# A change to a kernel

A Trainium2 kernel in raw Bass. Each change is traced through the code before it is run; then its result is given, and at the end why.

## The inputs

From the reference program:

~~~python
kernel_name = 'mk_decoder_preln_d1_seqx_r2_2f8133'
~~~

The reference program's inputs, by name, type and shape:

~~~text
x: float32 [32, 256, 512]
ctx_1024: float32 [32, 256, 512]
L0_xattn_w_sim: float32 [1536]
L0_xattn_b_sim: float32 [1]
L0_xattn_W_qv: float32 [2048, 512]
L0_xattn_b_qv: float32 [512]
L0_ffn_W_r: float32 [512, 512]
L0_ffn_W_k: float32 [512, 512]
L0_ffn_W_v: float32 [512, 512]
L0_ffn_mu_r: float32 [512]
L0_ffn_mu_k: float32 [512]
~~~

## The kernel

This version passes the check below. Parts that the changes do not touch are left out, as marked.

~~~python
from contextlib import ExitStack
import concourse.bass as bass
from concourse import mybir
ACT = mybir.ActivationFunctionType
ALU = mybir.AluOpType
AX = mybir.AxisListType
F32 = mybir.dt.float32
F32R = mybir.dt.float32r
P = 128
B, S, D = 32, 256, 512
H = 16
HD = D // H
TT = S // P
C = D // P
G = C
R = H // G
# ... lines 17 to 35 stand in the diff
    at = [f for f, _ in fills].index(name)
    through = [LATE[stage] - (n <= at) for n, (_, stage) in enumerate(fills)]
    if isinstance(i, int):
        return SETUP_FILLS + sum(min(max(i - late, 0), B) for late in through)
    return i * len(fills) + (SETUP_FILLS - sum(through))
def build(nc, x, ctx_in, w_sim, b_sim, w_qv, b_qv, w_r, w_k, w_v, mu_r, mu_k, out):
    with ExitStack() as stack:
        def sb(name, shape, dt=F32):
            return stack.enter_context(nc.sbuf_tensor(name, shape, dt))
        def sem(name):
            return stack.enter_context(nc.semaphore(name))
        ident = sb("ident", [P, P])
# ... lines 48 to 54 left out
        mu = {"xk": sb("mu_k_col", [P, C]), "xr": sb("mu_r_col", [P, C])}
        one_less_mu = {"xk": sb("one_less_mu_k", [P, C]), "xr": sb("one_less_mu_r", [P, C])}
        wqv1 = sb("wqv1", [P, C, D])
        wqv4 = sb("wqv4", [P, C, D])
        wqv2 = [sb(f"wqv2_{h}", [P, C, D], F32R) for h in ("hi", "lo")]
        wqv3 = [sb(f"wqv3_{h}", [P, C, D], F32R) for h in ("hi", "lo")]
        wT = {n: [sb(f"{n}_{h}", [P, C, D], F32R) for h in ("hi", "lo")] for n in ("wrT", "wkT", "wvT")}
        ctx_sb = sb("ctx_sb", [P, TT, D])
        xn = sb("xn", [P, TT, D + HD])
        x1 = sb("x1", [P, TT, D])
        x1b = sb("x1b", [P, TT, D])
# ... lines 66 to 72 stand in the diff
        tmp = [sb(f"tmp{n}", [P, D]) for n in range(2)]
        eTf = sb("eTf", [P, C, S])
        eT = [sb(f"eT_{h}", [P, C, S], F32R) for h in ("hi", "lo")]
        xT = [sb(f"xT_{h}", [P, C, S], F32R) for h in ("hi", "lo")]
        yT = sb("yT", [P, C, S + 1])
        area_c = sb("area_c", [P, 2 * C * S], F32R)
# ... lines 79 to 85 left out
        cT, kaT, ewT, ehT = (pair(t, C, S) for t in (area_c, area_k, area_e, area_e))
        xrT, hqT, xkT = (pair(t, C, S) for t in (area_x, area_x, area_m))
        c_rows = pair(area_m, TT, D)
        aT = pair(area_c, TT, S, step=TT * S)
        weff = [pair((area_c, area_k)[c // 2], 1, D, base=(c % 2) * D) for c in range(C)]
# ... lines 91 to 95 left out
        e_w1 = sb("e_w1", [P, TT])
        neg_max = sb("neg_max", [P, TT])
        a_sum = sb("a_sum", [P, TT])
# ... lines 99 to 104 left out
        hc = sb("hc", [P, C])
        ps = {n: stack.enter_context(nc.psum_tensor(n, [P, D], F32)) for n in BANKS}
        ps_scores = stack.enter_context(nc.psum_tensor("ps_scores", [P, R, D], F32))
        filled = {n: sem(f"filled_{n}") for n in BANKS}
        drained = {n: sem(f"drained_{n}") for n in BANKS}
        x_loaded, ctx_loaded, x1_loaded, out_stored = map(sem, ("x_loaded", "ctx_loaded", "x1_loaded", "out_stored"))
        small_loaded, w_turned, w_split, wqv_loaded = map(sem, ("small_loaded", "w_turned", "w_split", "wqv_loaded"))
        stage_loaded = [sem(f"stage_loaded_{n}") for n in range(4)]
        w_hi, consts_ready, ident_zero, mu_less, yT_zero = map(
            sem, ("w_hi", "consts_ready", "ident_zero", "mu_less", "yT_zero"))
        stats_done = {n: sem(f"stats_done_{n}") for n in "xey"}
        moments_done = {n: sem(f"moments_done_{n}") for n in "xey"}
        var_done = {n: sem(f"var_done_{n}") for n in "xey"}
        rstd_done = {n: sem(f"rstd_done_{n}") for n in "xey"}
        normed = {n: sem(f"normed_{n}") for n in "xey"}
# ... lines 120 to 133 stand in the diff
        ub_max_ready, batt_ready, ub_rsum_ready, hc_ready = map(
            sem, ("ub_max_ready", "batt_ready", "ub_rsum_ready", "hc_ready"))
        def wait(eng, semaphore, value):
            if not isinstance(value, int) or value > 0:
                eng.wait_ge(semaphore, value)
        def wait_filled(eng, name, i):
            eng.wait_ge(filled[BANK[name]], fill_number(name, i))
        def wait_drained(eng, name, i):
            eng.wait_ge(drained[BANK[name]], fill_number(name, i))
        def stages(i):
# ... lines 144 to 156 stand in the diff
            first = max(LATE.values())
            last = B - 1 + min(LATE.values())
            for i in range(min(LATE.values()), first):
                step(i, stages(i))
            with eng.Fori(first, last + 1) as i:
                step(i, set(LATE))
# ... lines 163 to 168 left out
        def wait_stage_free(eng):
            eng.wait_ge(w_turned, 3)
            eng.wait_ge(w_split, len(staged) - 6)
        block = stack.enter_context(nc.Block())
        @block.sync
        def _(sp):
# ... lines 175 to 179 left out
            for n, (name, h) in enumerate(staged):
                if n >= len(stage):
                    sp.wait_ge(w_turned, (n - len(stage)) // 2 + 1)
                src = wqv[int(name[-1]) - 1, h] if name in ("wqv2", "wqv3") else \
                    dram[name].rearrange("(h c p) d -> h p c d", h=2, p=P)[h]
                sp.dma_start(stage[n % len(stage)][:], src).then_inc(stage_loaded[n % len(stage)], 16)
                if n == 3:
                    sp.dma_start(ctx_sb[:], cv[0]).then_inc(ctx_loaded, 16)
            for h in range(2):
                sp.dma_start(wqv1[:, 2 * h:2 * h + 2, :], wqv[0, h]).then_inc(wqv_loaded, 16)
# ... lines 190 to 195 stand in the diff
                    wait(sp, normed["e"], TT * n)
                    wait(sp, x1b_ready, n)
                    sp.dma_start(x1[:], xv[n]).then_inc(x1_loaded, 16)
                if "xa" in on and not (isinstance(m, int) and m == B - 1):
                    sp.wait_ge(ctx_split, m + 1)
                    sp.dma_start(ctx_sb[:], cv[m + 1]).then_inc(ctx_loaded, 16)
                if "ffn" in on:
# ... lines 203 to 212 stand in the diff
        def _(pool):
            pool.memset(ident[:], 0.0).then_inc(ident_zero, 1)
            pool.memset(neg_half[:], -0.5).then_inc(consts_ready, 1)
            pool.memset(neg_shift[:], -SHIFT).then_inc(consts_ready, 1)
            pool.memset(xn[:, :, D:], 1.0).then_inc(consts_ready, 1)
            pool.memset(yT[:, :, 0:1], 0.0).then_inc(consts_ready, 1)
# ... lines 219 to 237 left out
            def mask(n, g):
                pool.wait_ge(probs_ready, G * n + g + 1)
                pool.sem_inc(pool_passed, 1)
                for k in range(TT):
                    diag = probs[:, :, 2 * k * P:(2 * k + 1) * P]
                    last = pool.affine_select(out=diag, in_=diag, compare_op=ALU.is_ge, fill=0.0, base=0,
                                              pattern=[[0, R], [1, P]], channel_multiplier=-1)
                last.then_inc(probs_masked, 1)
            def add_out(i, l, t):
                wait_drained(pool, f"v{t}", i)
# ... lines 248 to 253 stand in the diff
                        wait_stage_free(pool)
                    else:
                        wait_drained(pool, "h0", i - 1)
                        wait_drained(pool, "h1", i - 1)
                    for t in range(TT):
# ... lines 259 to 267 stand in the diff
                        wait_filled(pool, "k1", i)
                    pool.sem_inc(pool_passed, 1)
                    for t in range(TT):
                        last = pool.tensor_scalar(c_rows[0][:, t, :], ctx_sb[:, t, :], 1.0, 0.0, ALU.mult, ALU.add)
                    last.then_inc(ctx_hi, 1)
                    pool.wait_ge(ctx_hi, m + 1)
                    for t in range(TT):
# ... lines 275 to 290 stand in the diff
                    root("y", m)
            steps(pool, step)
        @block.scalar
        def _(act):
            def copy(dst, src):
                return act.activation(dst, src, ACT.Copy)
            done = 0
            for n, name in enumerate(("wkT", "wrT", "wvT")):
                for kc in range(C):
                    bank = BANKS[kc]
                    act.wait_ge(filled[bank], n + 1)
                    act.activation(wT[name][0][:, kc, :], ps[bank][:], ACT.Copy,
                                   scale=0.5 if name == "wvT" else 1.0).then_inc(w_hi, 1)
            for n in range(6, len(staged)):
                name, h = staged[n]
                dst = (wqv2 if name == "wqv2" else wqv3)[0]
# ... lines 307 to 312 stand in the diff
                    wait_filled(act, f"pv{g - 1}", n)
                elif not isinstance(n, int) or n > 0:
                    wait_filled(act, f"pv{G - 1}", n - 1)
                act.activation(probs[:], ps_scores[:, :, 0:3 * P], ACT.Exp, bias=neg_shift[:], scale=SCALE)\
                    .then_inc(probs_ready, 1)
# ... lines 318 to 393 stand in the diff
            n_hi = 0
            for n, name in enumerate(("wkT", "wrT", "wvT")):
                for kc in range(C):
                    bank = BANKS[kc]
                    n_hi += 1
                    dve.wait_ge(w_hi, n_hi)
                    dve.scalar_tensor_tensor(wT[name][1][:, kc, :], ps[bank][:], 0.5 if name == "wvT" else 1.0,
                                             wT[name][0][:, kc, :].bitcast(F32), ALU.mult, ALU.subtract)\
# ... lines 402 to 415 left out
            def psum_lo(name, dst, done, per, b, i):
                for h in range(2):
                    bank = BANK[f"{name}{h}"]
                    dve.wait_ge(done, per * b + h + 1)
                    dve.tensor_tensor(dst[1][:, 2 * h:2 * h + 2, :], half(ps[bank][:]),
                                      dst[0][:, 2 * h:2 * h + 2, :].bitcast(F32), ALU.subtract)\
                        .then_inc(drained[bank], 1)
# ... lines 423 to 429 stand in the diff
                for t in range(TT):
                    dve.bn_stats(stats[n][:, t, :], src[:, t, :]).then_inc(stats_done[n], 1)
                dve.wait_ge(stats_done[n], TT * (b + 1))
                dve.sem_inc(dve_passed, 1)
                for t in range(TT):
                    dve.bn_aggr(moments[n][:, t, :], stats[n][:, t, :]).then_inc(moments_done[n], 1)
                dve.wait_ge(moments_done[n], TT * (b + 1))
                dve.tensor_scalar(var[n][:], moments[n][:, :, 1], EPS, None, ALU.add).then_inc(var_done[n], 1)
            def normalise(n, dst, src, b):
                dve.wait_ge(rstd_done[n], b + 1)
# ... lines 440 to 460 stand in the diff
                dve.wait_ge(den_ready, G * n + g + 1)
# ... lines 462 to 505 stand in the diff
                    dve.wait_ge(e_w1_ready, TT * (m + 1))
                    dve.scalar_tensor_tensor(u[:], neg_max[:], -1.0, e_w1[:], ALU.mult, ALU.add).then_inc(u_ready, 1)
                    dve.wait_ge(a_rsum_ready, m + 1)
# ... lines 509 to 531 stand in the diff
                        .then_inc(ub_max_ready, 1)
                    wait_drained(dve, "ub", i)
                    dve.reciprocal(ub_rsum[:], ub_sum[:]).then_inc(ub_rsum_ready, 1)
                    wait_tmp(dve, "hc", i)
                    dve.wait_ge(ub_rsum_ready, m + 1)
                    for c in range(C):
# ... lines 538 to 583 stand in the diff
                    for t in range(TT):
                        dve.tensor_tensor_reduce(tmp[t][:], e[:, t, :], w1_row[:], 1.0, b_sim_col[:], ALU.mult,
                                                 ALU.add, e_w1[:, t:t + 1]).then_inc(e_w1_ready, 1)
                if "xa" in on:
                    wait(dve, out_stored, 16 * TT * m)
                    for t in range(TT):
# ... lines 590 to 592 left out
                        dve.tensor_tensor(x2[:, t, :], ps[BANK[f"h{t}"]][:], x1b[:, t, :], ALU.add)\
                            .then_inc(drained[BANK[f"h{t}"]], 1)
# ... lines 595 to 602 stand in the diff
            def transpose(dst, src, n=P):
                return pe.transpose(dst, src, ident[:])
            def product(dst, lhs, rhs, start, stop):
                last = None
                for n, (x, w) in enumerate(((0, 0), (0, 1), (1, 0))):
                    last = pe.matmul(dst, lhs[x], rhs[w], start=start and n == 0, stop=stop and n == 2)
                return last
            def claim(name, i):
                pe.wait_ge(drained[BANK[name]], fill_number(name, i) - 1)
                return ps[BANK[name]]
            def parts(pair, *index):
                return [t[index] for t in pair]
# ... lines 615 to 628 left out
            def turn(name, src, i):
                for h in range(2):
                    dst = claim(f"{name}{h}", i)
                    for c in range(2 * h, 2 * h + 2):
                        for t in range(TT):
                            at = (c % 2) * S + t * P
                            last = transpose(dst[:, at:at + P], src(t, c))
                    last.then_inc(filled[BANK[f"{name}{h}"]], 1)
            def scores(n, g):
                if g:
                    pe.wait_ge(probs_ready, G * n + g)
                else:
                    wait(pe, probs_ready, G * n)
                for k in range(TT):
                    q = slice(k * P, S)
                    at = slice(k * S, k * S + S - k * P)
                    for nth, (lhs, rhs) in enumerate(((0, 0), (0, 1), (1, 0))):
                        for r in range(R):
                            rows = slice(r * HD, (r + 1) * HD)
                            last = pe.matmul(ps_scores[:, r, at], xT[lhs][rows, g, k * P:(k + 1) * P],
                                             xT[rhs][rows, g, q], start=nth == 0, stop=nth == 2)
                last.then_inc(scores_ready, 1)
# ... lines 651 to 665 left out
            def tokens_by(name, i, pairs, t):
                dst = claim(name, i)
                todo = [(x, w, c) for x, w in pairs for c in range(C)]
                for n, (x, w, c) in enumerate(todo):
                    last = product(dst[:], parts(x, ALL, c, slice(t * P, (t + 1) * P)), parts(w, ALL, c, ALL),
                                   n == 0, n == len(todo) - 1)
# ... lines 672 to 677 stand in the diff
                if "att" in on:
# ... lines 679 to 693 stand in the diff
                        dst = claim(f"k{h}", i)
                        for d in range(2 * h, 2 * h + 2):
                            for c in range(C):
                                last = product(dst[:, (d % 2) * S:(d % 2 + 1) * S],
# ... lines 698 to 721 stand in the diff
                    for j in range(TT):
                        for t in range(TT):
# ... lines 724 to 742 stand in the diff
                    for h in range(2):
                        dst = claim(f"hq{h}", i)
                        for c in range(2 * h, 2 * h + 2):
                            for j in range(TT):
                                last = product(dst[:, (c % 2) * S:(c % 2 + 1) * S],
                                               parts(c_rows, ALL, j, slice(c * P, (c + 1) * P)),
                                               parts(aT, ALL, j, ALL), j == 0, j == TT - 1)
# ... lines 750 to 773 stand in the diff
            steps(pe, step)
_INS = ["x", "ctx_1024", "L0_xattn_w_sim", "L0_xattn_b_sim", "L0_xattn_W_qv", "L0_xattn_b_qv", "L0_ffn_W_r",
# ... lines 776 to 788 left out
~~~

## The check

Each version is built for the chip and then run in the instruction-level simulator with its race detector on. The run must end, and the outputs must be finite and agree with the reference within bounds. A version can fail by a data race, a semaphore race, a deadlock, NaN or inf, wrong values, a read of memory that it has not written, or a refusal by the build. The simulator fills memory that was never written with NaN and refuses most reads of bytes that still belong to an earlier tile. The race detector takes semaphore waits and drains, with what follows from them, as order. Queue order serves between TensorE's matmuls and transposes, except in the row-tile case below; on another engine it does not order a compute instruction's write after an earlier compute instruction's read, whatever the distance. It also counts as data races, when nothing orders them, two engines on one PSUM bank and 32-partition quadrant, reads included; two matmuls from different row tiles of one tiling mode into one bank and quadrant; and two Pool instructions in which different Q7 cores both read or both write the same 16 partitions, the cores being counted from each operand's start partition. A wait on an engine's compute instruction covers its earlier compute instructions. Most reads of SBUF or PSUM bytes last written under another tensor's name are refused, padding included.

## Change 1, to the kernel above

~~~diff
--- before.py
+++ after.py
@@ -17,19 +17,21 @@
 EPS = 1e-5
 SCALE = HD ** -0.5
 SHIFT = D * SCALE / 2
+MERGE_ORDER = [2, 3, 0, 1]
 LATE = {"pre": -1, "att": 0, "xa": 1, "ffn": 2}
 FILLS = {
-    "T0": [("eT0", "xa"), ("yT0", "ffn"), ("cT0", "xa"), ("sim", "xa"), ("aT", "xa"), ("ub", "xa"),
+    "T0": [("eT0", "xa"), ("cT0", "xa"), ("yT0", "ffn"), ("sim", "xa"), ("aT", "xa"), ("ub", "xa"),
            ("xT0", "pre")],
-    "T1": [("eT1", "xa"), ("yT1", "ffn"), ("cT1", "xa"), ("pv0", "att"), ("pv1", "att"),
+    "T1": [("eT1", "xa"), ("cT1", "xa"), ("yT1", "ffn"), ("pv0", "att"), ("pv1", "att"),
            ("pv2", "att"), ("pv3", "att"), ("xT1", "pre")],
     "D0": [("k0", "ffn"), ("r0", "ffn"), ("r1", "ffn"), ("hq0", "xa"), ("h0", "xa")],
     "D1": [("k1", "ffn"), ("v0", "ffn"), ("v1", "ffn"), ("hq1", "xa"), ("h1", "xa")],
 }
 BANK = {name: bank for bank, fills in FILLS.items() for name, _ in fills}
 BANKS = list(FILLS)
-TMP_USES = [("xk", "ffn", 2), ("ew", "xa", 2), ("xr", "ffn", 2), ("ka", "ffn", 2), ("hc", "xa", C),
-            ("eh", "xa", 2), ("weff", "xa", C), ("e_w1", "att", TT)]
+TMP_USES = [("ew", "xa", "ew", 2, 2), ("xr", "ffn", "xr", 2, 2), ("ka", "ffn", "ka", 2, 2), ("hc", "xa", "hc", C, C),
+            ("weff", "xa", "weff", C // 2, C), ("eh", "xa", "eh", 2, 2), ("weff_rest", "xa", "weff", C, C),
+            ("e_w1", "att", "e_w1", TT, TT)]
 SETUP_FILLS = 3
 def fill_number(name, i):
     fills = FILLS[BANK[name]]
@@ -66,7 +68,7 @@
         e = sb("e", [P, TT, D])
         x2 = sb("x2", [P, TT, D])
         y = sb("y", [P, TT, D])
-        x_in = y
+        x_in = e
         a = sb("a", [P, TT, S])
         probs = sb("probs", [P, R, 3 * P])
         pv_scaled = sb("pv_scaled", [P, TT, R, HD])
@@ -120,14 +122,15 @@
         scores_ready, probs_ready, probs_masked = map(sem, ("scores_ready", "probs_ready", "probs_masked"))
         den_ready, pv_scaled_ready, x1_ready, x1b_ready = map(
             sem, ("den_ready", "pv_scaled_ready", "x1_ready", "x1b_ready"))
-        eT_copied, cT_hi, xT_hi, aT_hi, hqT_hi = map(sem, ("eT_copied", "cT_hi", "xT_hi", "aT_hi", "hqT_hi"))
+        eT_hi, eT_split, cT_hi, xT_hi, aT_hi, hqT_hi = map(
+            sem, ("eT_hi", "eT_split", "cT_hi", "xT_hi", "aT_hi", "hqT_hi"))
         KINDS = ("ew", "xk", "xr", "ka", "eh", "weff")
         f_ready = {n: sem(f"{n}_f") for n in KINDS}
         hi_ready = {n: sem(f"{n}_hi") for n in KINDS}
         split = {n: sem(f"{n}_split") for n in KINDS}
         prev_scaled = {n: sem(f"{n}_prev_scaled") for n in ("xk", "xr")}
         ctx_hi, ctx_split = sem("ctx_hi"), sem("ctx_split")
-        pool_passed, dve_passed = sem("pool_passed"), sem("dve_passed")
+        pool_passed, dve_passed, sp_passed = map(sem, ("pool_passed", "dve_passed", "sp_passed"))
         out_ready = sem("out_ready")
         neg_max_ready, a_exp, a_rsum_ready, a_normed, e_w1_ready, u_ready = map(
             sem, ("neg_max_ready", "a_exp", "a_rsum_ready", "a_normed", "e_w1_ready", "u_ready"))
@@ -144,13 +147,15 @@
             return {n for n, late in LATE.items() if 0 <= i - late < B}
         def wait_tmp(eng, kind, i):
             tmp_used = {**split, "hc": hc_ready, "e_w1": e_w1_ready}
-            at = [k for k, _, _ in TMP_USES].index(kind)
+            at = [use[0] for use in TMP_USES].index(kind)
             for n in range(at - 1, at - 1 - len(TMP_USES), -1):
-                before, stage_name, per = TMP_USES[n]
+                _, stage_name, count, upto, per = TMP_USES[n]
                 j = i - (n < 0)
                 if not isinstance(i, int) or stage_name in stages(j):
-                    eng.wait_ge(tmp_used[before], per * (j - LATE[stage_name] + 1))
+                    eng.wait_ge(tmp_used[count], per * (j - LATE[stage_name]) + upto)
                     return
+        value_of = {n: [t[:] for t in tmp] for n in ("ew", "xr", "ka", "eh")}
+        value_of["xk"] = [y[:, h, :] for h in range(2)]
         def half(bank_ap):
             return bank_ap.rearrange("p (c s) -> p c s", c=2)
         def steps(eng, step):
@@ -190,6 +195,16 @@
                 sp.dma_start(wqv4[:, 2 * h:2 * h + 2, :], wqv[3, h]).then_inc(wqv_loaded, 16)
             def step(i, on):
                 p, n, m, l = i + 1, i, i - 1, i - 2
+                if "pre" in on:
+                    if "xa" in on:
+                        wait_filled(sp, "eT1", i)
+                        sp.sem_inc(sp_passed, 1)
+                        sp.wait_ge(e_w1_ready, TT * (m + 1))
+                    elif p:
+                        sp.wait_ge(normed["x"], TT * p)
+                    else:
+                        wait_stage_free(sp)
+                    sp.dma_start(x_in[:], xv[p]).then_inc(x_loaded, 16)
                 if "att" in on:
                     if isinstance(n, int) and n == 0:
                         wait_stage_free(sp)
@@ -203,10 +218,6 @@
                     for t in range(TT):
                         sp.wait_ge(out_ready, TT * l + t + 1)
                         sp.dma_start(ov[l][:, t], x2[:, t, :]).then_inc(out_stored, 16)
-                if "pre" in on:
-                    if "ffn" not in on:
-                        wait(sp, normed["x"], TT * p)
-                    sp.dma_start(x_in[:], xv[p]).then_inc(x_loaded, 16)
             steps(sp, step)
             sp.wait_ge(out_stored, 16 * TT * B)
         @block.gpsimd
@@ -248,6 +259,8 @@
                 pool.tensor_tensor(x2[:, t, :], x2[:, t, :], y[:, t, :], ALU.add).then_inc(out_ready, 1)
             def step(i, on):
                 p, n, m, l = i + 1, i, i - 1, i - 2
+                if "att" in on:
+                    mask(n, 0)
                 if "xa" in on:
                     pool.wait_ge(x1_ready, G * (m + 1))
                     if isinstance(m, int) and m == 0:
@@ -259,9 +272,13 @@
                         last = pool.tensor_tensor(x1b[:, t, :], x1[:, t, :], b_row[:], ALU.add)
                     last.then_inc(x1b_ready, 1)
                 if "att" in on:
-                    mask(n, 0)
                     mask(n, 1)
                 if "xa" in on:
+                    for h in range(2):
+                        pool.wait_ge(eT_hi, 2 * m + h + 1)
+                        pool.tensor_tensor(eT[1][:, 2 * h:2 * h + 2, :], eTf[:, 2 * h:2 * h + 2, :],
+                                           eT[0][:, 2 * h:2 * h + 2, :].bitcast(F32), ALU.subtract)\
+                            .then_inc(eT_split, 1)
                     pool.wait_ge(ctx_loaded, 16 * (m + 1))
                     wait_filled(pool, "cT1", i)
                     if "ffn" in on:
@@ -275,16 +292,16 @@
                         last = pool.tensor_tensor(c_rows[1][:, t, :], ctx_sb[:, t, :],
                                                   c_rows[0][:, t, :].bitcast(F32), ALU.subtract)
                     last.then_inc(ctx_split, 1)
-                if "ffn" in on:
-                    add_out(i, l, 0)
                 if "att" in on:
                     mask(n, 2)
-                if "ffn" in on:
-                    add_out(i, l, 1)
-                if "att" in on:
-                    mask(n, 3)
                 if "pre" in on:
                     root("x", p)
+                if "ffn" in on:
+                    add_out(i, l, 0)
+                if "att" in on:
+                    mask(n, 3)
+                if "ffn" in on:
+                    add_out(i, l, 1)
                 if "att" in on:
                     root("e", n)
                 if "xa" in on:
@@ -307,6 +324,7 @@
                 wait_staged(act, n)
                 copy(dst[:, 2 * h:2 * h + 2, :], stage[n % len(stage)][:]).then_inc(w_hi, 1)
             act.wait_ge(consts_ready, 5)
+            act.wait_ge(mu_less, 2)
             def exp_scores(n, g):
                 act.wait_ge(scores_ready, G * n + g + 1)
                 if g:
@@ -318,76 +336,90 @@
             def split_hi(kind, dst, b):
                 for h in range(2):
                     act.wait_ge(f_ready[kind], 2 * b + h + 1)
-                    copy(dst[0][:, 2 * h:2 * h + 2, :], half(tmp[h][:])).then_inc(hi_ready[kind], 1)
+                    copy(dst[0][:, 2 * h:2 * h + 2, :], half(value_of[kind][h])).then_inc(hi_ready[kind], 1)
+            def scale_prev(kind):
+                for h in range(2):
+                    for c in range(2 * h, 2 * h + 2):
+                        last = act.activation(half(value_of[kind][h])[:, c % 2, :], yT[:, c, 0:S], ACT.Copy,
+                                              scale=one_less_mu[kind][:, c:c + 1])
+                    last.then_inc(prev_scaled[kind], 1)
             def psum_hi(name, dst, done, i):
                 for h in range(2):
                     wait_filled(act, f"{name}{h}", i)
                     copy(dst[0][:, 2 * h:2 * h + 2, :], half(ps[BANK[f"{name}{h}"]][:])).then_inc(done, 1)
             def step(i, on):
                 p, n, m, l = i + 1, i, i - 1, i - 2
-                if "xa" in on:
-                    for h in range(2):
-                        wait_filled(act, f"eT{h}", i)
-                        src = half(ps[BANK[f"eT{h}"]][:])
-                        copy(eT[0][:, 2 * h:2 * h + 2, :], src)
-                        copy(eTf[:, 2 * h:2 * h + 2, :], src).then_inc(eT_copied, 1)
-                if "att" in on:
-                    exp_scores(n, 0)
-                if "ffn" in on:
-                    for h in range(2):
-                        wait_filled(act, f"yT{h}", i)
-                        copy(yT[:, 2 * h:2 * h + 2, 1:], half(ps[BANK[f"yT{h}"]][:]))\
-                            .then_inc(drained[BANK[f"yT{h}"]], 1)
-                if "xa" in on:
-                    psum_hi("cT", cT, cT_hi, i)
-                if "ffn" in on:
-                    split_hi("xk", xkT, l)
-                if "att" in on:
-                    exp_scores(n, 1)
-                if "xa" in on:
-                    split_hi("ew", ewT, m)
-                if "ffn" in on:
-                    split_hi("xr", xrT, l)
-                    for h in range(2):
-                        wait_filled(act, f"k{h}", i)
-                        act.activation(y[:, h, :], ps[BANK[f"k{h}"]][:], ACT.Relu).then_inc(drained[BANK[f"k{h}"]], 1)
-                if "xa" in on:
-                    wait_filled(act, "sim", i)
-                    act.wait_ge(neg_max_ready, m + 1)
-                    for t in range(TT):
-                        last = act.activation(a[:, t, :], ps["T0"][:, t * S:(t + 1) * S], ACT.Exp,
-                                              bias=neg_max[:, t:t + 1], accum_out=a_sum[:, t:t + 1])
-                        last.then_inc(a_exp if t == 0 else drained[BANK["sim"]], 1)
-                if "ffn" in on:
-                    split_hi("ka", kaT, l)
+                def merged_hi(at):
+                    act.wait_ge(f_ready["weff"], C * m + at + 1)
+                    copy(weff[MERGE_ORDER[at]][0][:, 0, :], tmp[at % 2][:]).then_inc(hi_ready["weff"], 1)
                 def tanh(t):
                     wait_filled(act, f"r{t}", i)
                     act.activation(y[:, t, :], ps[BANK[f"r{t}"]][:], ACT.Tanh, scale=0.5)\
                         .then_inc(drained[BANK[f"r{t}"]], 1)
+                if "xa" in on:
+                    for h in range(2):
+                        wait_filled(act, f"eT{h}", i)
+                        copy(eTf[:, 2 * h:2 * h + 2, :], half(ps[BANK[f"eT{h}"]][:]))\
+                            .then_inc(drained[BANK[f"eT{h}"]], 1)
+                if "att" in on:
+                    exp_scores(n, 0)
+                if "xa" in on:
+                    psum_hi("cT", cT, cT_hi, i)
+                    split_hi("ew", ewT, m)
+                if "ffn" in on:
+                    for h in range(2):
+                        wait_filled(act, f"yT{h}", i)
+                        copy(yT[:, 2 * h:2 * h + 2, 1:], half(ps[BANK[f"yT{h}"]][:]))\
+                            .then_inc(drained[BANK[f"yT{h}"]], 1)
+                    wait_drained(act, "yT1", i)
+                    scale_prev("xk")
+                    split_hi("xk", xkT, l)
+                if "att" in on:
+                    exp_scores(n, 1)
+                if "ffn" in on:
+                    wait_tmp(act, "xr", i)
+                    scale_prev("xr")
+                if "xa" in on:
+                    wait_filled(act, "sim", i)
+                    act.wait_ge(neg_max_ready, m + 1)
+                    for t in range(TT):
+                        last = act.activation(a[:, t, :], ps["T0"][:, t * S:(t + 1) * S], ACT.Exp,
+                                              bias=neg_max[:, t:t + 1], accum_out=a_sum[:, t:t + 1])
+                        last.then_inc(a_exp if t == 0 else drained[BANK["sim"]], 1)
+                    wait_drained(act, "eT1", i)
+                    for h in range(2):
+                        copy(eT[0][:, 2 * h:2 * h + 2, :], eTf[:, 2 * h:2 * h + 2, :]).then_inc(eT_hi, 1)
+                if "ffn" in on:
+                    split_hi("xr", xrT, l)
+                    for h in range(2):
+                        wait_filled(act, f"k{h}", i)
+                        act.activation(y[:, h, :], ps[BANK[f"k{h}"]][:], ACT.Relu).then_inc(drained[BANK[f"k{h}"]], 1)
+                    split_hi("ka", kaT, l)
+                if "att" in on:
+                    exp_scores(n, 2)
                 if "ffn" in on:
                     tanh(0)
-                if "att" in on:
-                    exp_scores(n, 2)
                 if "xa" in on:
                     wait_filled(act, "aT", i)
                     copy(aT[0], half(ps[BANK["aT"]][:])).then_inc(aT_hi, 1)
                 if "ffn" in on:
                     tanh(1)
+                if "att" in on:
+                    exp_scores(n, 3)
                 if "xa" in on:
                     act.wait_ge(ub_max_ready, m + 1)
                     act.activation(batt, ps[BANK["ub"]][:, 0:S], ACT.Exp, bias=ub_neg_max[:],
                                    accum_out=ub_sum[:]).then_inc(drained[BANK["ub"]], 1)
-                if "att" in on:
-                    exp_scores(n, 3)
-                if "xa" in on:
+                    merged_hi(0)
+                    merged_hi(1)
                     psum_hi("hq", hqT, hqT_hi, i)
-                    split_hi("eh", ehT, m)
+                    for h in range(2):
+                        wait_drained(act, f"hq{h}", i)
+                        copy(ehT[0][:, 2 * h:2 * h + 2, :], half(tmp[h][:])).then_inc(hi_ready["eh"], 1)
+                    merged_hi(2)
+                    merged_hi(3)
                 if "pre" in on:
                     psum_hi("xT", xT, xT_hi, i)
-                if "xa" in on:
-                    for c in range(C):
-                        act.wait_ge(f_ready["weff"], C * m + c + 1)
-                        copy(weff[c][0][:, 0, :], tmp[c % 2][:]).then_inc(hi_ready["weff"], 1)
             steps(act, step)
         @block.vector
         def _(dve):
@@ -423,7 +455,7 @@
             def split_lo(kind, dst, b):
                 for h in range(2):
                     dve.wait_ge(hi_ready[kind], 2 * b + h + 1)
-                    dve.tensor_tensor(dst[1][:, 2 * h:2 * h + 2, :], half(tmp[h][:]),
+                    dve.tensor_tensor(dst[1][:, 2 * h:2 * h + 2, :], half(value_of[kind][h]),
                                       dst[0][:, 2 * h:2 * h + 2, :].bitcast(F32), ALU.subtract)\
                         .then_inc(split[kind], 1)
             def layernorm_stats(n, src, b):
@@ -440,21 +472,15 @@
                 for t in range(TT):
                     dve.tensor_scalar(dst(t), src(t), moments[n][:, t, 0:1], rstd[n][:, t:t + 1],
                                       ALU.subtract, ALU.mult).then_inc(normed[n], 1)
-            def mix(kind, b, i):
-                wait_tmp(dve, kind, i)
-                for h in range(2):
-                    for c in range(2 * h, 2 * h + 2):
-                        last = dve.tensor_scalar(half(tmp[h][:])[:, c % 2, :], yT[:, c, 0:S],
-                                                 one_less_mu[kind][:, c:c + 1], None, ALU.mult)
-                    last.then_inc(prev_scaled[kind], 1)
+            def mix(kind, b):
                 for h in range(2):
                     dve.wait_ge(prev_scaled[kind], 2 * b + h + 1)
                     for c in range(2 * h, 2 * h + 2):
-                        part = half(tmp[h][:])[:, c % 2, :]
+                        part = half(value_of[kind][h])[:, c % 2, :]
                         last = dve.scalar_tensor_tensor(part, yT[:, c, 1:], mu[kind][:, c:c + 1], part,
                                                         ALU.mult, ALU.add)
                     last.then_inc(f_ready[kind], 1)
-            def attend(n, g):
+            def scale_values(n, g):
                 wait_filled(dve, f"pv{g}", n)
                 o = ps["T1"][:].rearrange("p (t r d) -> p t r d", t=TT, r=R)
                 dve.reciprocal(r_den[:, g, :, :], o[:, :, :, HD]).then_inc(den_ready, 1)
@@ -462,44 +488,58 @@
                 dve.tensor_tensor(pv_scaled[:], o[:, :, :, 0:HD],
                                   r_den[:, g, :, :].unsqueeze(3).to_broadcast([P, TT, R, HD]), ALU.mult)\
                     .then_inc(drained[BANK[f"pv{g}"]], 1)
+            def add_values(n, g):
                 wait_drained(dve, f"pv{g}", n)
                 if g == 0:
                     dve.wait_ge(x1_loaded, 16 * (n + 1))
                 part = x1[:, :, g * P:(g + 1) * P].rearrange("p t (r d) -> p t r d", r=R)
                 dve.tensor_tensor(part, part, pv_scaled[:], ALU.add).then_inc(x1_ready, 1)
+            def attend(n, g):
+                scale_values(n, g)
+                add_values(n, g)
             def step(i, on):
                 p, n, m, l = i + 1, i, i - 1, i - 2
-                if "xa" in on:
-                    psum_lo("eT", eT, eT_copied, 2, m, i)
-                    psum_lo("cT", cT, cT_hi, 2, m, i)
-                if "ffn" in on:
-                    wait_drained(dve, "yT0", i)
-                    wait_drained(dve, "yT1", i)
-                    mix("xk", l, i)
-                    split_lo("xk", xkT, l)
-                if "att" in on:
-                    attend(n, 0)
+                def gate(t):
+                    wait_filled(dve, f"v{t}", i)
+                    wait_drained(dve, f"r{t}", i)
+                    dve.scalar_tensor_tensor(y[:, t, :], y[:, t, :], 1.0, ps[BANK[f"v{t}"]][:], ALU.add, ALU.mult)\
+                        .then_inc(drained[BANK[f"v{t}"]], 1)
+                def merge(at):
+                    c = MERGE_ORDER[at]
+                    dve.scalar_tensor_tensor(tmp[at % 2][:], wqv4[:, c, :], hc[:, c:c + 1], wqv1[:, c, :],
+                                             ALU.mult, ALU.add).then_inc(f_ready["weff"], 1)
+                def merged_lo(at):
+                    dst = weff[MERGE_ORDER[at]]
+                    dve.wait_ge(hi_ready["weff"], C * m + at + 1)
+                    dve.tensor_tensor(dst[1][:, 0, :], tmp[at % 2][:], dst[0][:, 0, :].bitcast(F32),
+                                      ALU.subtract).then_inc(split["weff"], 1)
                 if "xa" in on:
                     wait_tmp(dve, "ew", i)
                     for h in range(2):
+                        wait_drained(dve, f"eT{h}", i)
                         for c in range(2 * h, 2 * h + 2):
                             last = dve.tensor_scalar(half(tmp[h][:])[:, c % 2, :], eTf[:, c, :], w3_col[:, c:c + 1],
                                                      w2_col[:, c:c + 1], ALU.mult, ALU.add)
                         last.then_inc(f_ready["ew"], 1)
+                if "ffn" in on:
+                    wait(dve, out_ready, TT * l)
+                    normalise("y", lambda t: y[:, t, :], lambda t: x2[:, t, :], l)
+                if "xa" in on:
+                    psum_lo("cT", cT, cT_hi, 2, m, i)
                     split_lo("ew", ewT, m)
                 if "ffn" in on:
-                    mix("xr", l, i)
-                    split_lo("xr", xrT, l)
+                    mix("xk", l)
+                    split_lo("xk", xkT, l)
+                if "att" in on:
+                    scale_values(n, 0)
                 if "xa" in on:
                     wait_filled(dve, "sim", i)
                     dve.tensor_reduce(neg_max[:], half(ps["T0"][:]), AX.X, ALU.max, negate=True)\
                         .then_inc(neg_max_ready, 1)
-                if "ffn" in on:
-                    wait_tmp(dve, "ka", i)
-                    for h in range(2):
-                        wait_drained(dve, f"k{h}", i)
-                        dve.tensor_tensor(tmp[h][:], y[:, h, :], y[:, h, :], ALU.mult).then_inc(f_ready["ka"], 1)
-                    split_lo("ka", kaT, l)
+                if "att" in on:
+                    add_values(n, 0)
+                if "ffn" in on:
+                    mix("xr", l)
                 if "xa" in on:
                     wait_drained(dve, "sim", i)
                     dve.reciprocal(a_rsum[:], a_sum[:]).then_inc(a_rsum_ready, 1)
@@ -509,23 +549,26 @@
                     for t in range(TT):
                         dve.tensor_scalar(a[:, t, :], a[:, t, :], a_rsum[:, t:t + 1], None, ALU.mult)\
                             .then_inc(a_normed, 1)
+                if "ffn" in on:
+                    split_lo("xr", xrT, l)
+                    wait_tmp(dve, "ka", i)
+                    for h in range(2):
+                        wait_drained(dve, f"k{h}", i)
+                        dve.tensor_tensor(tmp[h][:], y[:, h, :], y[:, h, :], ALU.mult).then_inc(f_ready["ka"], 1)
+                    split_lo("ka", kaT, l)
                 if "att" in on:
                     attend(n, 1)
-                def gate(t):
-                    wait_filled(dve, f"v{t}", i)
-                    wait_drained(dve, f"r{t}", i)
-                    dve.scalar_tensor_tensor(y[:, t, :], y[:, t, :], 1.0, ps[BANK[f"v{t}"]][:], ALU.add, ALU.mult)\
-                        .then_inc(drained[BANK[f"v{t}"]], 1)
-                if "ffn" in on:
-                    gate(0)
+                if "pre" in on:
+                    dve.wait_ge(x_loaded, 16 * (p + 1))
+                    layernorm_stats("x", x_in, p)
                 if "xa" in on:
                     dve.wait_ge(aT_hi, m + 1)
                     dve.tensor_tensor(aT[1], half(ps[BANK["aT"]][:]), aT[0].bitcast(F32), ALU.subtract)\
                         .then_inc(drained[BANK["aT"]], 1)
+                if "ffn" in on:
+                    gate(0)
                 if "att" in on:
                     attend(n, 2)
-                if "ffn" in on:
-                    gate(1)
                 if "xa" in on:
                     wait_filled(dve, "ub", i)
                     dve.tensor_reduce(ub_neg_max[:], ps[BANK["ub"]][:, 0:S], AX.X, ALU.max, negate=True)\
@@ -538,46 +581,42 @@
                         dve.tensor_tensor_reduce(tmp[c // 2][:, (c % 2) * S:(c % 2 + 1) * S], eTf[:, c, :], batt,
                                                  ub_rsum[:], 0.0, ALU.mult, ALU.add, hc[:, c:c + 1])\
                             .then_inc(hc_ready, 1)
-                    dve.wait_ge(hc_ready, C * (m + 1))
-                    psum_split = [(h, BANK[f"hq{h}"]) for h in range(2)]
-                    for h, bank in psum_split:
-                        dve.wait_ge(hqT_hi, 2 * m + h + 1)
-                        dve.tensor_tensor(tmp[h][:], ps[bank][:], eTf[:, 2 * h:2 * h + 2, :].rearrange(
-                            "p c s -> p (c s)"), ALU.mult).then_inc(f_ready["eh"], 1)
-                        dve.tensor_tensor(hqT[1][:, 2 * h:2 * h + 2, :], half(ps[bank][:]),
-                                          hqT[0][:, 2 * h:2 * h + 2, :].bitcast(F32), ALU.subtract)\
-                            .then_inc(drained[bank], 1)
-                    split_lo("eh", ehT, m)
-                if "att" in on:
-                    attend(n, 3)
-                if "pre" in on:
-                    dve.wait_ge(x_loaded, 16 * (p + 1))
-                    layernorm_stats("x", x_in, p)
-                    if "att" in on:
-                        wait_filled(dve, "pv3", i)
-                    normalise("x", lambda t: xn[:, t, 0:D], lambda t: x_in[:, t, :], p)
-                    psum_lo("xT", xT, xT_hi, 2, p, i)
-                if "xa" in on:
-                    def merge(c):
-                        dve.scalar_tensor_tensor(tmp[c % 2][:], wqv4[:, c, :], hc[:, c:c + 1], wqv1[:, c, :],
-                                                 ALU.mult, ALU.add).then_inc(f_ready["weff"], 1)
-                    def merged_lo(c):
-                        dve.wait_ge(hi_ready["weff"], C * m + c + 1)
-                        dve.tensor_tensor(weff[c][1][:, 0, :], tmp[c % 2][:], weff[c][0][:, 0, :].bitcast(F32),
-                                          ALU.subtract).then_inc(split["weff"], 1)
+                if "ffn" in on:
+                    gate(1)
+                if "xa" in on:
                     wait_tmp(dve, "weff", i)
                     merge(0)
                     merge(1)
                     merged_lo(0)
-                    dve.wait_ge(split["weff"], C * m + 1)
+                    merged_lo(1)
+                    wait_tmp(dve, "eh", i)
+                    for h in range(2):
+                        bank = BANK[f"hq{h}"]
+                        dve.wait_ge(hqT_hi, 2 * m + h + 1)
+                        dve.tensor_tensor(hqT[1][:, 2 * h:2 * h + 2, :], half(ps[bank][:]),
+                                          hqT[0][:, 2 * h:2 * h + 2, :].bitcast(F32), ALU.subtract)
+                        dve.tensor_tensor(tmp[h][:], ps[bank][:], eTf[:, 2 * h:2 * h + 2, :].rearrange(
+                            "p c s -> p (c s)"), ALU.mult).then_inc(drained[bank], 1)
+                    split_lo("eh", ehT, m)
+                if "att" in on:
+                    attend(n, 3)
+                if "xa" in on:
+                    wait_tmp(dve, "weff_rest", i)
                     merge(2)
-                    merged_lo(1)
-                    dve.wait_ge(split["weff"], C * m + 2)
                     merge(3)
                     merged_lo(2)
                     merged_lo(3)
+                if "pre" in on:
+                    if "att" in on:
+                        wait_filled(dve, "pv3", i)
+                    normalise("x", lambda t: xn[:, t, 0:D], lambda t: x_in[:, t, :], p)
                 if "att" in on:
                     layernorm_stats("e", x1, n)
+                if "pre" in on:
+                    psum_lo("xT", xT, xT_hi, 2, p, i)
+                if "att" in on:
+                    if "pre" in on:
+                        dve.wait_ge(normed["x"], TT * (p + 1))
                     normalise("e", lambda t: e[:, t, :], lambda t: x1[:, t, :], n)
                     dve.wait_ge(normed["e"], TT * (n + 1))
                     wait_tmp(dve, "e_w1", i)
@@ -595,8 +634,6 @@
                     wait_drained(dve, "h0", i)
                     wait_drained(dve, "h1", i)
                     layernorm_stats("y", x2, m)
-                    wait(dve, out_ready, TT * m)
-                    normalise("y", lambda t: y[:, t, :], lambda t: x2[:, t, :], m)
             steps(dve, step)
         @block.tensor
         def _(pe):
@@ -672,6 +709,14 @@
                 last.then_inc(filled[BANK[name]], 1)
             def step(i, on):
                 p, n, m, l = i + 1, i, i - 1, i - 2
+                def weighted(name, source, weights, t):
+                    tokens_by(f"{name}{t}", i, [(source, wT[weights])], t)
+                def features(t, lhs, rhs, start, stop):
+                    for c in range(C):
+                        last = product(ps[BANK[f"h{t}"]][:], parts(lhs, ALL, c, slice(t * P, (t + 1) * P)), rhs(c),
+                                       start and c == 0, stop and c == C - 1)
+                    if stop:
+                        last.then_inc(filled[BANK[f"h{t}"]], 1)
                 if "xa" in on:
                     pe.wait_ge(normed["e"], TT * (m + 1))
                     turn("eT", lambda t, c: e[:, t, c * P:(c + 1) * P], i)
@@ -679,15 +724,24 @@
                     wait_drained(pe, "xT1", i - 1)
                     wait_drained(pe, "xT0", i - 1)
                     scores(n, 0)
+                if "xa" in on:
+                    pe.wait_ge(ctx_loaded, 16 * (m + 1))
+                    turn("cT", lambda t, c: ctx_sb[:, t, c * P:(c + 1) * P], i)
                 if "ffn" in on:
                     pe.wait_ge(normed["y"], TT * (l + 1))
                     turn("yT", lambda t, c: y[:, t, c * P:(c + 1) * P], i)
-                if "xa" in on:
-                    pe.wait_ge(ctx_loaded, 16 * (m + 1))
-                    turn("cT", lambda t, c: ctx_sb[:, t, c * P:(c + 1) * P], i)
-                if "att" in on:
+                if "att" in on:
+                    scores(n, 1)
                     values(n, 0)
-                    scores(n, 1)
+                if "xa" in on:
+                    pe.wait_ge(split["ew"], 2 * (m + 1))
+                    wait_drained(pe, "cT1", i)
+                    dst = claim("sim", i)
+                    for t in range(TT):
+                        for c in range(C):
+                            last = product(dst[:, t * S:(t + 1) * S], parts(ewT, ALL, c, slice(t * P, (t + 1) * P)),
+                                           parts(cT, ALL, c, ALL), c == 0, c == C - 1)
+                    last.then_inc(filled[BANK["sim"]], 1)
                 if "ffn" in on:
                     pe.wait_ge(split["xk"], 2 * (l + 1))
                     for h in range(2):
@@ -698,24 +752,12 @@
                                                parts(wT["wkT"], ALL, c, slice(d * P, (d + 1) * P)),
                                                parts(xkT, ALL, c, ALL), c == 0, c == C - 1)
                         last.then_inc(filled[BANK[f"k{h}"]], 1)
-                if "xa" in on:
-                    pe.wait_ge(split["ew"], 2 * (m + 1))
-                    wait_drained(pe, "cT1", i)
-                    dst = claim("sim", i)
-                    for t in range(TT):
-                        for c in range(C):
-                            last = product(dst[:, t * S:(t + 1) * S], parts(ewT, ALL, c, slice(t * P, (t + 1) * P)),
-                                           parts(cT, ALL, c, ALL), c == 0, c == C - 1)
-                    last.then_inc(filled[BANK["sim"]], 1)
                 if "att" in on:
                     values(n, 1)
+                    scores(n, 2)
                 if "ffn" in on:
                     pe.wait_ge(split["xr"], 2 * (l + 1))
-                    tokens_by("r0", i, [(xrT, wT["wrT"])], 0)
-                    pe.wait_ge(split["ka"], 2 * (l + 1))
-                    tokens_by("v0", i, [(kaT, wT["wvT"])], 0)
-                if "att" in on:
-                    scores(n, 2)
+                    weighted("r", xrT, "wrT", 0)
                 if "xa" in on:
                     pe.wait_ge(a_normed, TT * (m + 1))
                     dst = claim("aT", i)
@@ -724,19 +766,21 @@
                             last = transpose(dst[:, j * S + t * P:j * S + (t + 1) * P], a[:, t, j * P:(j + 1) * P])
                     last.then_inc(filled[BANK["aT"]], 1)
                 if "ffn" in on:
-                    tokens_by("r1", i, [(xrT, wT["wrT"])], 1)
+                    pe.wait_ge(split["ka"], 2 * (l + 1))
+                    weighted("v", kaT, "wvT", 0)
+                    weighted("r", xrT, "wrT", 1)
                 if "att" in on:
                     values(n, 2)
-                if "ffn" in on:
-                    tokens_by("v1", i, [(kaT, wT["wvT"])], 1)
+                    scores(n, 3)
                 if "xa" in on:
                     pe.wait_ge(u_ready, m + 1)
                     dst = claim("ub", i)
                     for t in range(TT):
-                        last = pe.matmul(dst[:, t * P:(t + 1) * P], u[:, t:t + 1].to_broadcast([P, P]), ident[:], start=True, stop=True)
+                        last = pe.matmul(dst[:, t * P:(t + 1) * P], u[:, t:t + 1].to_broadcast([P, P]), ident[:],
+                                         start=True, stop=True)
                     last.then_inc(filled[BANK["ub"]], 1)
-                if "att" in on:
-                    scores(n, 3)
+                if "ffn" in on:
+                    weighted("v", kaT, "wvT", 1)
                 if "xa" in on:
                     pe.wait_ge(ctx_split, m + 1)
                     wait_drained(pe, "aT", i)
@@ -750,24 +794,19 @@
                         last.then_inc(filled[BANK[f"hq{h}"]], 1)
                 if "att" in on:
                     values(n, 3)
-                def features(t, lhs, rhs, start, stop):
-                    for c in range(C):
-                        last = product(ps[BANK[f"h{t}"]][:], parts(lhs, ALL, c, slice(t * P, (t + 1) * P)), rhs(c),
-                                       start and c == 0, stop and c == C - 1)
-                    if stop:
-                        last.then_inc(filled[BANK[f"h{t}"]], 1)
                 if "xa" in on:
                     wait_drained(pe, "hq0", i)
                     wait_drained(pe, "hq1", i)
                     for t in range(TT):
                         features(t, hqT, lambda c: parts(wqv2, ALL, c, ALL), True, False)
+                    pe.wait_ge(split["eh"], 2 * (m + 1))
+                    for t in range(TT):
+                        features(t, ehT, lambda c: parts(wqv3, ALL, c, ALL), False, False)
                 if "pre" in on:
                     pe.wait_ge(normed["x"], TT * (p + 1))
                     turn("xT", lambda t, c: xn[:, t, c * P:(c + 1) * P], i)
                 if "xa" in on:
-                    pe.wait_ge(split["eh"], 2 * (m + 1))
-                    for t in range(TT):
-                        features(t, ehT, lambda c: parts(wqv3, ALL, c, ALL), False, False)
+                    pe.wait_ge(eT_split, 2 * (m + 1))
                     pe.wait_ge(split["weff"], C * (m + 1))
                     for t in range(TT):
                         features(t, eT, lambda c: parts(weff[c], ALL, 0, ALL), False, True)
~~~

### Trace

1. Hunks in order.
 - Constants: `MERGE_ORDER`; T0 and T1 put cT before yT; `TMP_USES` gains `count` and `upto`, loses xk and splits weff.
 - `x_in` becomes `e`.
 - Semaphores: `eT_hi`, `eT_split`, `sp_passed`.
 - `wait_tmp` rewritten; `value_of["xk"]` is `y`.
 - SP: the x load moves first with new waits.
 - Pool: `mask(n, 0)` first, eT low part added, `root("x")` and `add_out` reordered.
 - Act: `mu_less` wait, `scale_prev`, eT high part from `eTf`, new order, `merged_hi`.
 - DVE: `mix` halved, attend split, y normalise moved to the next iteration, x stats earlier, weff merged in halves around eh.
 - PE: reordered fills; eh features before xT; `eT_split` wait.

2. Do the fills match `FILLS`? PE order on T0 is eT0, cT0, yT0, sim, aT, ub, xT0. On T1 it is eT1, cT1, yT1, pv0 to pv3, xT1. On D0 it is k0, r0, r1, hq0, h0; on D1 k1, v0, v1, hq1, h1. All match. Count for eT1 at i=1: setup 3, xT1 at i=-1 gives 1, i=0 gives 5, eT1 gives 1: 10. The formula gives 3+1+0+0+4+2=10.
 Each fill has one drained increment: eT by the Act copy to `eTf`, cT DVE, yT Act, sim Act (t=1), hq by the second DVE op, the others as named. Each claim waits for the previous drain, so increments by different engines stay ordered.

3. `wait_tmp` counts. i=0, e_w1: no earlier stage on, no wait. i=1, ew: e_w1 with j=0, 2*0+2=2. i=2, ew: 2*1+2=4, what i=0 and i=1 gave. i=33, xr: ew is off, e_w1 at j=32 is off, then weff_rest at j=32: 4*31+4=128, the total of 32 batches. hc waits split ka; weff waits hc_ready 4m+4, which covers the read of `hc`; eh waits split weff 4m+2; weff_rest waits split eh 2m+2; e_w1 waits 4m+4.

4. Can Act write `tmp` for xr while ew is still read? `wait_tmp(act, "xr", i)` waits for split ew, which DVE raises only after `hi_ready["ew"]`. Both reads are behind it. For eh, DVE writes `tmp[h]` after split weff reached 4m+2, itself after Act's `merged_hi(0)` and `(1)`. `merge(2)` writes after split eh, behind Act's copy.

5. New tenant `e` for x. Readers of old `e`: the PE turn and DVE e_w1 of batch m. SP waits `eT1` filled and `e_w1_ready` TT*(m+1), then loads. At i=-1 p=0 takes `wait_stage_free`; at i=0 p=1 waits normed x 2. The e normalise overwrites it after `dve.wait_ge(normed["x"], TT * (p + 1))`, and that wait covers the earlier `bn_stats` reads too. `x_loaded` orders the DMA's write before DVE.

6. `y`. The normalise writes it after out_ready TT*l, so Pool's reads of the last batch are over. At i=2 the value is 0 and nothing has used `y` in the loop. PE turns it; Act's `scale_prev("xk")` writes it only after both yT fills. Relu writes it after k filled, and PE waited split xk, behind both readers. DVE's square is read before tanh overwrites: Act waited `f_ready["ka"]`. `x2` is still intact at the delayed normalise, because `add_out` waits for gate(t), later on DVE. Moments of y are rewritten after DVE waits on its own h drains, later than the normalise.

7. `yT` on Act: copies, then `wait_drained(act, "yT1", i)`, then the scaled reads; the wait covers yT0's copy also. The column-0 memset is behind consts_ready 5. `one_less_mu` has the added wait `mu_less` 2; its increments stand in left-out lines. A [P,1] scale is legal on ACTIVATE by the Trainium skill's ScalarE page. The next yT copy comes after Act's wait on `f_ready["xr"]`, behind Act's own and DVE's reads.

8. eT. `eTf` is rewritten after the next eT fill. PE had waited `eT_split` (Pool's read) and split eh (DVE's reads) before that fill. `eT[0]` is written after own drain eT1; PE's earlier features precede the eT fill. Pool writes `eT[1]` after `eT_hi`; PE waits 2*(m+1) before the weff features. Pool touches SBUF only.

9. Shared areas. `weff[2]`, `weff[3]` lie in area_k with kaT. Is kaT still being read by v1 when `merged_hi(0)` writes? DVE's `gate(1)` waits v1 filled, then `merge(0)` raises f_ready, which Act awaits: closed. `weff[0]`, `weff[1]` lie in area_c with aT; `merge(2)` comes after split eh, itself after hq1 filled, the last read of aT. ehT follows sim's read of ewT through Act's sim wait. hqT is written after hq filled, later than r1. c_rows waits for k1 filled, so xkT is free. In the next iteration each area is first rewritten behind a fill later than all features.

10. Deadlock, steady iteration. Act: eTf, exp0, cT, ew, yT, xk, exp1, xr scale, sim, eT_hi, xr, k, ka, exp2, tanh0, aT, tanh1, exp3, ub, merged 0 and 1, hq, eh, merged 2 and 3, xT. exp1 needs scores1 and values0: PE does both before sim, values0 needs mask0 and yT1 drained, both earlier. sim's neg_max on DVE follows scale_values 0, not add_values 0. exp2 needs values1, whose mask1 precedes Pool's wait for `eT_hi`. r1 needs tanh0, issued before Act's aT wait. exp3 needs values2: mask2 follows exp2 and c_rows, which needs k1, already filled. DVE's attend2 follows gate0, which needs v0 and tanh0. v1 needs gate0; hq needs gate1 and tanh1.

11. Could hq and eh cross? Act issues both hqT copies before waiting hq0 drained; DVE needs only those. DVE's x normalise needs root x, which Pool does before add_out0; e needs root e, after add_out1, whose gate1 is long past. xT_hi needs normed x. SP waits for x at i depend on eT1 and the previous e_w1, and x1's load awaits x1b after mask0, before DVE's add_values 0. No cycle.

12. PSUM banks: Act now reads eT alone. DVE reads sim before `neg_max_ready`; aT and hq reads by DVE follow the hi increments; ub follows max, then Exp. No two engines share a bank unordered. The Trainium skill's PSUM page has a first_mm clear cover its bank: hq features start h0 and h1, eh and weff add, and xT uses T0 and T1, so the partial sums survive.

13. Tails. i=31 has no pre, so the normed x wait is skipped; i=32 runs xa and ffn; i=33 normalises y for l=31 with out_ready 62 and rstd from i=32. Memory does not grow; two more semaphores are needed.

14. Nothing found fails. The riskiest new access is Act's write of xk scratch into `y`, closed by the wait on the yT1 fill. What is left is the unseen `mu_less` counts and stage layout. The forecast is a pass.

Verdict before the run: it passes the check (chance of passing: 85 in 100).

### Result

The version failed with a data race.

~~~text
RaceCondition: Single-core race (core 0)
READ(x1) without proper synchronization with prior op WRITE(x1) which is DVE instruction #44, but this READ is only synchronized with DVE instructions through #43.
Prior Instruction I-966 : DVE TensorTensor wait:S[drained_T1]>=8 out=[dt.float32@x1_set+384:[[1024, 128], [512, 2], [1, 128]]] in=[dt.float32@x1_set+384:[[1024, 128], [512, 2], [1, 128]], dt.float32@pv_scaled_set:[[256, 128], [1, 256]]] op=AluOpType.add  update:S[x1_ready]++1
Current Instruction I-971 : DVE BNStats out=[dt.float32@stats_e_set:[[12, 128], [1, 6]]] in=[dt.float32@x1_set:[[1024, 128], [1, 512]]]  update:S[stats_done_e]++1
~~~

## Trying a fix

In batch 0, the DVE `bn_stats` of `layernorm_stats("e", x1, n)` reads `x1` while the last `add_values` write may be pending. The write, I-966, starts at column 384, so g is 3; its wait `drained_T1` >= 8 is pv3's number at i=0 (3 setup fills, xT1, four pv). Order reaches DVE #43, and the add is #44. Before the change, x statistics stood between the two, and their own `stats_done` wait covered the add. Change 1 moved `layernorm_stats("x", x_in, p)` ahead of `attend(n, 2)`. At i=0 only pv3's fill and rstd of x are awaited afterwards, and neither follows the add. With xa on, the later merge waits cover it. A wait on `x1_ready` at the read supplies the order in every iteration and keeps the early statistics.

~~~diff
--- before.py
+++ after.py
@@ -612,4 +612,5 @@
                     normalise("x", lambda t: xn[:, t, 0:D], lambda t: x_in[:, t, :], p)
                 if "att" in on:
+                    dve.wait_ge(x1_ready, G * (n + 1))
                     layernorm_stats("e", x1, n)
                 if "pre" in on:
~~~

Each batch raises `x1_ready` G = 4 times, all from earlier DVE adds, so the threshold is 4 at n=0 and 128 at n=31. No other engine raises it, and all four adds precede the wait, so neither a deadlock nor a semaphore race follows. The wait covers both token tiles. The remaining risk is a fault hidden in the steady iterations or the tails, or in unseen lines; the recounted orders of `tmp`, `y`, `e` and the banks showed none. Chance of passing: 85 in 100.

The patched version passed the check.

The passing run confirms that the wait on `x1_ready` orders the last add before both `bn_stats` reads, and that no further fault was hidden in the simulated trips; the patched version was not run on a chip. The patch cures the fault and keeps the early x statistics. From i=1 the merge waits already gave this order, so there the wait repeats it.

## Why change 1 failed

The rule is the check's: DVE queue order gives no read-after-write, so the read of `x1` needs a wait, or a drain, that orders it after the last add.

Before the change two covers stood there at i=0. One was the x statistics, which the tries name. The other was `psum_lo("xT", ...)`: its `xT_hi` follows PE's wait on the x `normed`, raised by DVE after the add. The change moved it below the e statistics, so both covers went. Either one left in its place would have sufficed.

The Trainium skill's VectorE page measures stale reads between consecutive DVE ops, removed by one intervening op. Two normalise ops intervene here, so those measurements do not show a stale read for this pair, which is not run on a chip. The page also says that AWS's compiler treats a same-engine read-after-write as needing a semaphore.

The trace in hindsight. The forecast of the trace was wrong. No step visited `x1` between `add_values(n, 3)` and `layernorm_stats("e", x1, n)`. Step 1 did not list that `psum_lo("xT", xT, xT_hi, 2, p, i)` moved below the e statistics. It listed "x stats earlier" without asking what their waits had covered, and step 5 looked only at `e`. Step 13 ran the last iterations but not i=0, the one trip with "att" on and "xa" off.

Step 14's "Nothing found fails" therefore assumed that DVE order, or some wait, carried `x1` to `bn_stats`. Listing the DVE waits after the last add at i=0 shows pv3 filled and `rstd_done`, neither raised after it. The failing version prints no DVE wait on `x1_ready`; the patched version has one.

The counts in steps 2 and 3 recount correctly: 10 for eT1 at i=1, 128 for xr at i=33.

To carry over. When a change moves a wait-bearing block out from between a DVE write and a later DVE read of the same buffer, in either direction, list what the DVE has waited for since the last write of that buffer, in each prologue or tail trip where other stages are off as well as in the steady ones, because DVE queue order is not a read-after-write order.
